# A change to a kernel

A Trainium2 kernel in raw Bass for eight cores. Each change is traced through the code before it is run; then its result is given, and at the end why.

## The reference

~~~python
import numpy as np
import jax
import jax.numpy as jnp
def _softmax(x, axis=-1):
    return jax.nn.softmax(x, axis=axis)
def _gelu(x):
    return jax.nn.gelu(x, approximate=True)
def _silu(x):
    return jax.nn.silu(x)
def _sigmoid(x):
    return jax.nn.sigmoid(x)
def _layernorm(x, axis=-1, eps=1e-5):
    m = jnp.mean(x, axis=axis, keepdims=True)
    v = jnp.var(x, axis=axis, keepdims=True)
    return (x - m) / jnp.sqrt(v + eps)
def _scatter_add(tgt, idx, src, axis=0):
    return tgt.at[idx].add(src)
def _segment_sum(src, seg, n):
    return jax.ops.segment_sum(src, seg, n)
kernel_name = 'mk_seq_preln_d1_jaxref_1024_d74f6b'
def setup_inputs(seed: int = 0):
    np.random.seed(seed)
    _w = jnp.asarray
    def _L0_attn_setup():
        import math
        import jax, jax.numpy as jnp
        import numpy as np
        HEADS = 16
        REL_WINDOW = 128
        key = jax.random.key(seed)
        k1, k2, k3, k4, k5 = jax.random.split(key, 5)
        b, s, d = (2, 2048, 1024)
        hd = d // HEADS
        R = 2 * REL_WINDOW + 1
        return {'x': jax.random.normal(k1, (b, s, d), dtype=jnp.float32), 'Wqkv': jax.random.normal(k2, (3 * d, d), dtype=jnp.float32) * (1.0 / math.sqrt(d)), 'bqkv': jax.random.normal(k3, (3 * d,), dtype=jnp.float32) * 0.02, 'Wr': jax.random.normal(k4, (R, hd), dtype=jnp.float32) * (1.0 / math.sqrt(hd)), 'br': jax.random.normal(k5, (R,), dtype=jnp.float32) * 0.02}
    _L0_attn_in = _L0_attn_setup()
    def _L0_ffn_setup():
        import jax, jax.numpy as jnp
        import numpy as np
        H_DIM, E_DIM = (1024, 512)
        N_SHARED, N_ROUTED, TOP_K = (2, 16, 4)
        B, S = (4, 2048)
        key = jax.random.key(seed)
        ks = jax.random.split(key, 6)
        sc = 1.0 / np.sqrt(H_DIM)
        ec = 1.0 / np.sqrt(E_DIM)
        return {'x': jax.random.normal(ks[0], (B, S, H_DIM), dtype=jnp.float32), 'shared_up': jax.random.uniform(ks[1], (N_SHARED, E_DIM, H_DIM), jnp.float32, -sc, sc), 'shared_down': jax.random.uniform(ks[2], (N_SHARED, H_DIM, E_DIM), jnp.float32, -ec, ec), 'routed_up': jax.random.uniform(ks[3], (N_ROUTED, E_DIM, H_DIM), jnp.float32, -sc, sc), 'routed_down': jax.random.uniform(ks[4], (N_ROUTED, H_DIM, E_DIM), jnp.float32, -ec, ec), 'router_w': jax.random.uniform(ks[5], (N_ROUTED, H_DIM), jnp.float32, -sc, sc)}
    _L0_ffn_in = _L0_ffn_setup()
    _d = {
        "L0_attn_x": _L0_attn_in["x"],
        "L0_attn_Wqkv": _L0_attn_in["Wqkv"],
        "L0_attn_bqkv": _L0_attn_in["bqkv"],
        "L0_attn_Wr": _L0_attn_in["Wr"],
        "L0_attn_br": _L0_attn_in["br"],
        "L0_ffn_shared_up": _L0_ffn_in["shared_up"],
        "L0_ffn_shared_down": _L0_ffn_in["shared_down"],
        "L0_ffn_routed_up": _L0_ffn_in["routed_up"],
        "L0_ffn_routed_down": _L0_ffn_in["routed_down"],
        "L0_ffn_router_w": _L0_ffn_in["router_w"],
    }
    _x0 = _d["L0_attn_x"]
    _d["L0_attn_x"] = jax.random.normal(jax.random.fold_in(jax.random.key(seed), 1), (4, 4096, 1024), dtype=_x0.dtype)
    del _x0
    return _d
def reference(L0_attn_x, L0_attn_Wqkv, L0_attn_bqkv, L0_attn_Wr, L0_attn_br, L0_ffn_shared_up, L0_ffn_shared_down, L0_ffn_routed_up, L0_ffn_routed_down, L0_ffn_router_w):
    def _L0_attn_ref(x, Wqkv, bqkv, Wr, br):
        import math
        import jax, jax.numpy as jnp
        import numpy as np
        HEADS = 16
        REL_WINDOW = 128
        b, s, d = x.shape
        h = HEADS
        hd = d // h
        w = REL_WINDOW
        scale = math.sqrt(d / h)
        qkv = (x @ Wqkv.T + bqkv).reshape(b, s, h, 3 * hd)
        q, k, v = jnp.split(qkv, 3, axis=-1)
        q = q.transpose(0, 2, 1, 3)
        k = k.transpose(0, 2, 1, 3)
        v = v.transpose(0, 2, 1, 3)
        content = jnp.einsum('bhik,bhjk->bhij', q, k) / scale
        idx = jnp.arange(s)
        offsets = jnp.clip(idx[None, :] - idx[:, None], -w, w) + w
        rp = jnp.einsum('bhik,rk->bhir', q, Wr) + br
        pos = jnp.take_along_axis(rp, jnp.broadcast_to(offsets, (b, h, s, s)), axis=-1)
        attn = jax.nn.softmax(content + pos, axis=-1)
        out = jnp.einsum('bhij,bhjk->bhik', attn, v)
        return out.transpose(0, 2, 1, 3).reshape(b, s, d)
    def _L0_ffn_ref(x, shared_up, shared_down, routed_up, routed_down, router_w):
        import jax, jax.numpy as jnp
        import numpy as np
        H_DIM, E_DIM = (1024, 512)
        N_SHARED, N_ROUTED, TOP_K = (2, 16, 4)
        B, S = (4, 2048)
        b, s, h = x.shape
        xt = x.reshape(-1, h)
        up_s = jnp.einsum('th,seh->tse', xt, shared_up)
        shared = jnp.einsum('tse,she->th', jax.nn.gelu(up_s, approximate=False), shared_down)
        probs = jax.nn.softmax(xt @ router_w.T, axis=-1)
        topk_p, topk_i = jax.lax.top_k(probs, TOP_K)
        gate = jnp.zeros_like(probs).at[jnp.arange(xt.shape[0])[:, None], topk_i].add(topk_p)
        up_r = jnp.einsum('th,reh->tre', xt, routed_up)
        act = jax.nn.gelu(up_r, approximate=False) * gate[:, :, None]
        routed = jnp.einsum('tre,rhe->th', act, routed_down)
        return (shared + routed).reshape(b, s, h)
    x = L0_attn_x
    x = x + _L0_attn_ref(_layernorm(x, axis=-1), L0_attn_Wqkv, L0_attn_bqkv, L0_attn_Wr, L0_attn_br)
    x = x + _L0_ffn_ref(_layernorm(x, axis=-1), L0_ffn_shared_up, L0_ffn_shared_down, L0_ffn_routed_up, L0_ffn_routed_down, L0_ffn_router_w)
    return x
~~~

## The kernel

This version passes the check below. Parts that the changes do not touch are left out, as marked.

~~~python
import contextlib
import numpy as np
import ml_dtypes
import concourse.bass as bass
import concourse.mybir as mybir
from concourse.bass_utils import run_bass_kernel_spmd
F32 = mybir.dt.float32
BF16 = mybir.dt.bfloat16
I32 = mybir.dt.int32
U32 = mybir.dt.uint32
AF = mybir.ActivationFunctionType
ALU = mybir.AluOpType
AX = mybir.AxisListType
BF = ml_dtypes.bfloat16
D, S, NQ = 1024, 4096, 2048
NE, ED = 16, 512
EPS = 1e-5
MSLACK = 24.0
NTILE = 79
SKIP = 1 << 20
GROUPS = [("k", 0), ("k", 1), ("q", 0), ("q", 1), ("k", 2), ("q", 2), ("k", 3), ("q", 3),
          ("k", 4), ("k", 5), ("k", 6), ("k", 7)]
NJ = 8 * len(GROUPS)
def projection_events():
    per_group = [4, 2, 2, 2, 2, 2, 2, 2, 4, 4, 2, 0]
    behind = [4, 3, 3, 2, 2, 2, 2, 2]
    ev, t, n = [("T", i) for i in range(4)], 4, 0
    for gi in range(len(GROUPS)):
        left = per_group[gi]
        for f in range(8):
            j = 8 * gi + f
            ev.append(("S", j))
            if left and (f % 2 == 1 or left > 4):
                ev.append(("T", t))
                t += 1
                left -= 1
            while n + (behind[n % 8] if n >= 8 else 2) <= j:
                ev.append(("N", n))
                n += 1
    return ev + [("N", m) for m in range(n, NJ)]
# ... lines 41 to 53 left out
ORDER = [chunk_order(b) for b in range(4)]
def band_parts(b, kc):
    out = []
    for qt in range(4 * b, 4 * b + 4):
        for p in range(3):
            if (qt - 1 + p) % 32 == kc:
                out.append((qt, p))
    return out
def pv_steps(n):
    out = []
    for m in (n - 3, n - 2):
        if 0 <= m < 1024 and (m + 3 if m % 32 == 0 else m + 2) == n:
            out.append(m)
    return out
def build_program():
    nc = bass.Bass("TRN2", target_bir_lowering=False)
    es = contextlib.ExitStack()
    din = lambda n, s, dt=F32: nc.dram_tensor(n, s, dt, kind="ExternalInput")
# ... lines 72 to 88 left out
    out_d = nc.dram_tensor("out", [NQ, D], F32, kind="ExternalOutput")
    k_hbm = nc.dram_tensor("k_hbm", [8, 128, S], BF16)
    q_hbm = nc.dram_tensor("q_hbm", [8, 128, NQ], BF16)
    v_hbm = nc.dram_tensor("v_hbm", [8, 128, 4160], BF16)
    aux_hbm = nc.dram_tensor("aux_hbm", [16, 34, NQ], BF16)
    rp_hbm = nc.dram_tensor("rp_hbm", [2, 8, 128, 512], BF16)
    xr_hbm = nc.dram_tensor("xr_hbm", [NQ, D], BF16)
    yk_hbm = nc.dram_tensor("yk_hbm", [NQ * 4, D], F32)
    wbf_hbm = nc.dram_tensor("wbf_hbm", [NE * 128, 8192], BF16)
    sbt = lambda n, s, dt: es.enter_context(nc.sbuf_tensor(n, s, dt))
    r1 = sbt("r1", [128, 32768], BF16)
    r2 = sbt("r2", [128, 16384], BF16)
    r3 = sbt("r3", [128, 8192], BF16)
    r4 = sbt("r4", [128, 22656], BF16)
    r7 = sbt("r7", [128, 12288], BF16)
    r8 = sbt("r8", [128, 8192], BF16)
    iden = sbt("iden_sb", [128, 128], BF16)
    idenf = sbt("idenf_sb", [128, 128], F32)
    utri = sbt("utri_sb", [128, 128], BF16)
    ones = sbt("ones_sb", [128, 128], BF16)
    brb = sbt("brb", [128, 260], F32)
    wrp = sbt("wrp", [128, 260], BF16)
    ovr = sbt("ovr_sb", [128, 2], F32)
    wrt = sbt("wrt_sb", [128, 128], BF16)
    io16 = sbt("io16_sb", [128, 16], F32)
    io80 = sbt("io80_sb", [128, 80], F32)
# ... lines 115 to 130 left out
    ps = lambda n: es.enter_context(nc.psum_tensor(n, [128, 1024], F32))
    S0, S1, PVt, MISC = ps("S0"), ps("S1"), ps("PVt"), ps("MISC")
    SC = [S0, S1]
    BANK = [S0[:, 0:512], S0[:, 512:1024], S1[:, 0:512], S1[:, 512:1024]]
    MA, MB = MISC[:, 0:512], MISC[:, 512:1024]
    MH = [MA, MB]
    def f32v(t, off, n):
        return t[:, off:off + 2 * n].bitcast(F32)
    xn_t = r1
    wk_s, wq_s, wv_s = r2[:, 0:8192], r2[:, 8192:16384], r3
    xin = [f32v(r7, 2048 * i, 1024) for i in range(3)]
    xnb = [r7[:, 6144 + 1024 * i:7168 + 1024 * i] for i in range(2)]
    kst = [r8[:, 512 * i:512 * i + 512] for i in range(4)] + [r4[:, 6144 + 512 * i:6656 + 512 * i] for i in range(4)]
    sq = [r8[:, 2048 + 512 * i:2560 + 512 * i] for i in range(6)]
    vst = [r7[:, 2048 + 2080 * i:4128 + 2080 * i] for i in range(2)]
    bvb = f32v(r8, 5152, 1024)
    wrf = r4[:, 20480:21504].bitcast(F32)
    wef = [r4[:, 21504:22016].bitcast(F32), r4[:, 22016:22528].bitcast(F32)]
    brsq = r4[:, 0:1024].bitcast(F32)
    wrsq = r4[:, 1024:1536]
    selq = r4[:, 4096:5120]
    wedge = r4[:, 5120:6144]
    eg = f32v(r4, 8192, 2048)
    nq = f32v(r4, 12288, 2048)
    hi = r4[:, 16384:18432]
    lo = r4[:, 18432:20480]
    kp = [[r2[:, p * 8192 + h * 4096:p * 8192 + (h + 1) * 4096] for h in range(2)] for p in range(2)]
    qp = [[r4[:, p * 4096 + h * 2048:p * 4096 + (h + 1) * 2048] for h in range(2)] for p in range(2)]
    vp = [r4[:, 8192 + p * 4160:8192 + (p + 1) * 4160] for p in range(2)]
    band = [r4[:, 16512 + p * 3072:16512 + (p + 1) * 3072] for p in range(2)]
    rpst = [r7[:, 0:2048], r7[:, 10240:12288]]
    pt = [r7[:, 2048 + 1024 * i:3072 + 1024 * i] for i in range(4)]
    ob = f32v(r7, 6144, 1024)
    tmp = f32v(r7, 8192, 256)
    xrs = r7[:, 9216:10240]
    h_t = [f32v(r1, 2048 * t, 1024) for t in range(16)]
    xt = [r3[:, c * 2048:(c + 1) * 2048] for c in range(4)] + [r8[:, c * 2048:(c + 1) * 2048] for c in range(4)]
    wup = [r2[:, 0:4096], r2[:, 4096:8192]]
    wdn = [r2[:, 8192:12288], r2[:, 12288:16384]]
    act = [r4[:, b * 4096:(b + 1) * 4096] for b in range(4)]
    rf = lambda off, n: f32v(r7, 2 * off, n)
    pr_ = rf(0, 256)
    mk_ = r7[:, 512:768]
    mx_ = rf(640, 128)
    ix_ = r7[:, 1536:1792].bitcast(U32)
    ixf = rf(896, 64)
    sm_ = rf(960, 64)
    oh_ = rf(1024, 1024)
    vl_ = rf(2048, 256)
    pd_ = rf(2304, 1280)
    pos = r7[:, 2 * 3584:2 * 3648].bitcast(I32)
    te_ = rf(3648, 128)
    idw = r7[:, 2 * 3776:2 * 3856].bitcast(I32)
    idf = rf(3856, 80)
    ef_ = rf(3936, 80)
    yid = r7[:, 8192:8352].bitcast(I32)
    xid = r7[:, 8352:8512].bitcast(I32)
    loi, hii = r7[:, 8512:8640].bitcast(I32), r7[:, 8640:8768].bitcast(I32)
    lob, hib = r7[:, 8768:8832], r7[:, 8832:8896]
    onlo = [r7[:, 9216 + 1536 * i:9728 + 1536 * i] for i in range(2)]
    onval = [r7[:, 9728 + 1536 * i:10368 + 1536 * i] for i in range(2)]
    onhi = [r7[:, 10368 + 1536 * i:10688 + 1536 * i] for i in range(2)]
    wb = [r3, r8, r2[:, 0:8192], r2[:, 8192:16384]]
    xd = [r4[:, 16384 + 1024 * i:17408 + 1024 * i] for i in range(6)]
    xdt = [r7[:, 2048 + 1024 * i:3072 + 1024 * i] for i in range(2)]
    ac2 = [r4[:, 512 * i:512 * i + 512] for i in range(2)]
    act_t = [r4[:, 1024 + 512 * i:1536 + 512 * i] for i in range(2)]
    yb = [f32v(r4, 2048 + 2048 * i, 1024) for i in range(5)]
    yin = [f32v(r3, 0, 4096), f32v(r8, 0, 4096), f32v(r2, 0, 4096), f32v(r2, 8192, 4096)]
    names = ("cst gcs wkl wql wvl zax ini idl eps wrm wrr xnv mvd sdd tpd xev kmm kev sqv nmm nrk nrq c1a c1b auxd axs "
             "vmm vev qkm ex pvm pvc otm epm epd rpm rpv bov st2 rs2 lxn ltm xtv xrd "
             "um gl dm dvd lgm lgr exr mkv rkm psv sto abv abm idv wcs w0l w1l "
             "tm2 xdv um2 gl2 ta2 tav dm2 ya yv fin k0l r0s r0t b0l rpf").split()
    s = {n: es.enter_context(nc.semaphore("s_" + n)) for n in names}
    many = lambda n, k: [es.enter_context(nc.semaphore(f"s_{n}{i}")) for i in range(k)]
    xl, ks, vs, kql, vpl = many("xl", 3), many("ks", 8), many("vs", 2), many("kql", 2), many("vpl", 5)
    wkp, wqp, hl = many("wkp", 8), many("wqp", 8), many("hlb", 4)
    rps, bl, xdl, wl, ys, yl = (many("rps", 2), many("bl", 2), many("xdl", 6), many("wl", 4), many("ys", 5),
                                many("yl", 4))
    events = projection_events()
    kdone = lambda gi: sum(1 for k, _ in GROUPS[:gi] if k == "k")
    qdone = lambda gi: sum(1 for k, _ in GROUPS[:gi] if k == "q")
    RPSTEP = [2, 4, 6, 8, 12, 14, 16, 18]
    EPSTEP = [5, 9]
    LNSTEP = [24, 27, 29, 31]
    RSSTEP = 22
    UORD = [(0, 0), (1, 0), (2, 0), (0, 1), (1, 1), (2, 1), (3, 0), (3, 1)]
    udone = lambda b: 4 * max(UORD.index((b, 0)), UORD.index((b, 1))) + 4
    rp0 = [s["r0s"], s["r0t"]]
    def wait_pair(E, ch):
        if ch == 0:
            E.wait_ge(s["k0l"], 16 * 8)
        else:
            E.wait_ge(kql[ch % 2], 16 * (8 + 6 * (ch // 2) if ch % 2 else 6 * (ch // 2)))
    def wait_band(E, B):
        if B == 0:
            E.wait_ge(s["b0l"], 32)
        else:
            E.wait_ge(bl[B % 2], 32 * ((B + 1) // 2))
    def wait_rp_store(E, B, g):
        if B == 0:
            E.wait_ge(rp0[g], 16)
        else:
            E.wait_ge(rps[g], 16 * B)
    tile_of = lambda j: (j % 4) * 20 + j // 4
    JOBS = [j for j in range(80) if tile_of(j) < NTILE]
    NJOB = len(JOBS)
    slot_groups = lambda d: [g for g in range(16) if 3 * g // 2 + 1 == d]
    def sync_program(E):
        def x_load(t):
            if t >= 3:
                E.wait_ge(s["xnv"], t - 2)
            E.dma_start(out=xin[t % 3], in_=x_i.ap()[t * 128:(t + 1) * 128, :]).then_inc(xl[t % 3], 16)
        for t in range(3):
            x_load(t)
        iden_all = iden[:, :]
# ... lines 247 to 255 left out
        for ev, j in events:
            if ev == "T" and j + 5 < 32:
                x_load(j + 5)
            elif ev == "S":
                kind, sl = GROUPS[j // 8]
                E.wait_ge(s["kev"], j + 1)
# ... lines 262 to 267 left out
        def rp_store(B, g):
            E.wait_ge(s["rpv"], 8 * B + 4 * g + 4)
            if B >= 2:
                wait_band(E, B - 2)
            E.dma_start(out=bass.AP(rp_hbm, ((B % 2) * 8 + 4 * g) * 65536, [[512, 128], [65536, 4], [1, 512]]),
                        in_=rpst[g].rearrange("p (a b) -> p a b", a=4)).then_inc(rps[g], 16)
        def band_load(B, g):
            wait_rp_store(E, B, g)
            if B >= 2:
                E.wait_ge(s["qkm"], 32 * (B - 1))
            E.dma_start(out=band[B % 2][:, g * 1536:(g + 1) * 1536].rearrange("p (a b) -> p a b", a=4),
                        in_=bass.AP(rp_hbm, ((B % 2) * 8 + 4 * g) * 65536 + 128,
                                    [[511, 128], [65536, 4], [1, 384]])).then_inc(bl[B % 2], 16)
        for B in range(32):
            if B + 1 < 32:
                for g in range(2):
                    rp_store(B + 1, g)
                    band_load(B + 1, g)
            if B >= 29:
                for u in range(4):
                    t = 4 * (B - 29) + u
                    E.wait_ge(s["lxn"], t + 1)
                    E.dma_start(out=xr_hbm.ap()[t * 128:(t + 1) * 128, :], in_=xrs).then_inc(s["xrd"], 16)
        for t in range(12, 16):
            E.wait_ge(s["lxn"], t + 1)
            E.dma_start(out=xr_hbm.ap()[t * 128:(t + 1) * 128, :], in_=xrs).then_inc(s["xrd"], 16)
        for i in range(5):
            E.wait_ge(ys[i], 16 * len(range(i, NJOB, 5)))
        for t in range(16):
            if t < 4:
                E.wait_ge(s["dm2"], 2 * NJOB)
            else:
                E.wait_ge(s["fin"], t - 3)
            E.dma_start(out=yin[t % 4].rearrange("p (a b) -> p a b", a=4),
                        in_=bass.AP(yk_hbm, t * 131072, [[1024, 128], [NQ * 1024, 4], [1, 1024]])).then_inc(yl[t % 4], 16)
            if t >= 2:
                E.wait_ge(s["fin"], t - 1)
# ... lines 305 to 309 left out
    def gpsimd_program(E):
# ... lines 311 to 323 left out
        E.dma_start(out=bass.AP(aux_hbm, 0, [[34 * NQ, 16], [1, 34 * NQ]]),
                    in_=bass.AP(zaux_i, 0, [[0, 16], [1, 34 * NQ]])).then_inc(s["zax"], 16)
        E.dma_start(out=wrt[:, :], in_=wrt_i.ap()).then_inc(s["zax"], 16)
# ... lines 327 to 346 left out
        def v_part(q):
            for c in range(2):
                E.wait_ge(vs[c], 16 * 2 * (q + 1))
            E.dma_start(out=vp[0][:, q * 1040:(q + 1) * 1040].rearrange("p (c n) -> p c n", c=8),
                        in_=bass.AP(v_hbm, q * 1040, [[4160, 128], [130, 8], [1, 130]])).then_inc(vpl[q], 16)
# ... lines 352 to 364 left out
        def h_load(t):
            E.dma_start(out=h_t[t], in_=x_i.ap()[t * 128:(t + 1) * 128, :]).then_inc(hl[t // 4], 16)
        def q_load(ch, h):
            p = ch % 2
            if ch >= 2:
                E.wait_ge(s["pvm"], 128 * (ch - 1))
            E.dma_start(out=qp[p][h][0:64, :], in_=q_hbm.ap()[ch, h * 64:(h + 1) * 64, :]).then_inc(kql[p], 16)
            E.dma_start(out=qp[p][h][64:98, :], in_=aux_hbm.ap()[2 * ch + h]).then_inc(kql[p], 16)
        def k_load(ch, h):
            p = ch % 2
            if ch == 1:
                E.dma_start(out=kp[p][h][64:98, :], in_=indk_i.ap()).then_inc(kql[p], 16)
            E.dma_start(out=kp[p][h][0:64, :], in_=k_hbm.ap()[ch, h * 64:(h + 1) * 64, :]).then_inc(kql[p], 16)
        def v_load(ch, half):
            o = 2080 * half
            E.dma_start(out=vp[ch % 2][:, o:o + 2080], in_=v_hbm.ap()[ch, :, o:o + 2080]).then_inc(vpl[4], 16)
        def cast(i):
            e, q = divmod(i, 4)
            E.dma_start(out=wbf_hbm.ap()[e * 128:(e + 1) * 128, q * 2048:(q + 1) * 2048],
                        in_=wall_i.ap()[(e + 2) * 128:(e + 3) * 128, q * 2048:(q + 1) * 2048]).then_inc(s["wcs"], 16)
        def shared0(q):
            E.wait_ge(s["pvm"], 128 * 7)
            E.dma_start(out=wup[q], in_=wall_i.ap()[q * 128:(q + 1) * 128, 0:4096]).then_inc(s["w0l"], 16)
# ... lines 388 to 394 left out
        jobs += [(940 + 30 * q, shared0, (q,)) for q in range(2)]
        for n, job, args in sorted(jobs, key=lambda j: j[0]):
            E.wait_ge(s["qkm"], n + 1)
            job(*args)
        E.wait_ge(s["pvm"], 1024)
        for q in range(2):
            E.dma_start(out=wdn[q], in_=wall_i.ap()[q * 128:(q + 1) * 128, 4096:8192]).then_inc(s["w1l"], 16)
        E.wait_ge(s["wcs"], 16 * 64)
        E.wait_ge(s["psv"], 1)
        last_w, last_x, last_y = E.to_reg(NE * 128 - 1), E.to_reg(NQ - 1), E.to_reg(4 * NQ - 1)
        def weights(j):
            l, t = j % 4, tile_of(JOBS[j])
            if j >= 4:
                E.wait_ge(s["dm2"], 2 * (j - 3))
            elif l < 3:
                E.wait_ge(s["um"], 32)
            else:
                E.wait_ge(s["dm"], 32)
            E.indirect_dma_start(out=wb[l][:, :], out_offset=None, in_=wbf_hbm.ap()[:, :],
                                 in_offset=bass.IndirectOffsetOnAxis(ap=idw[:, t:t + 1], axis=0),
                                 bounds_check=last_w, oob_is_err=False).then_inc(wl[l], 16)
        def rows(j):
            t = tile_of(JOBS[j])
            if j >= 6:
                E.wait_ge(s["tm2"], j - 5)
            E.indirect_dma_start(out=xd[j % 6], out_offset=None, in_=xr_hbm.ap()[:, :],
                                 in_offset=bass.IndirectOffsetOnAxis(ap=xid[:, t:t + 1], axis=0),
                                 bounds_check=last_x, oob_is_err=False).then_inc(xdl[j % 6], 16)
        def results(j):
            t = tile_of(JOBS[j])
            E.wait_ge(s["yv"], j + 1)
            E.wait_ge(s["ya"], j + 1)
            E.indirect_dma_start(out=yk_hbm.ap()[:, :],
                                 out_offset=bass.IndirectOffsetOnAxis(ap=yid[:, t:t + 1], axis=0),
                                 in_=yb[j % 5], in_offset=None, bounds_check=last_y,
                                 oob_is_err=False).then_inc(ys[j % 5], 16)
        for j in range(3):
            weights(j)
        E.wait_ge(s["xrd"], 16 * 16)
        E.wait_ge(s["idv"], 1)
        for j in range(6):
            rows(j)
        weights(3)
        for j in range(1, NJOB + 1):
            if j + 5 < NJOB:
                rows(j + 5)
            if j + 3 < NJOB:
                weights(j + 3)
            results(j - 1)
    def tensor_program(E):
        def mm(dst, lhsT, rhs, start, stop):
            return E.matmul(dst, lhsT, rhs, start=start, stop=stop, skip_group_check=True)
        E.wait_ge(s["idl"], 16)
        for kind, j in events:
            if kind == "T":
                E.wait_ge(s["xnv"], j + 1)
                if j >= 2:
                    E.wait_ge(s["xev"], j - 1)
                dst = MH[j % 2].bitcast(BF16)
                for c in range(8):
                    op = E.transpose(dst[:, c * 128:(c + 1) * 128], xnb[j % 2][:, c * 128:(c + 1) * 128], iden[:, :])
                op.then_inc(s["tpd"], 1)
            elif kind == "S":
                gk, sl = GROUPS[j // 8]
                fc = j % 8
# ... lines 460 to 464 left out
                for c in range(8):
                    op = mm(BANK[j % 4], w[:, fc * 1024 + c * 128:fc * 1024 + (c + 1) * 128],
                            xn_t[:, c * 4096 + sl * 512:c * 4096 + (sl + 1) * 512], c == 0, c == 7)
                op.then_inc(s["kmm"], 1)
                if j == 1:
                    E.wait_ge(s["wrm"], 1)
                    mm(PVt[0:32, 0:512], ones[0:64, 0:32], wrsq[0:64, :], True, True).then_inc(s["wrr"], 1)
            else:
                gi, fc = divmod(j, 8)
# ... lines 474 to 476 left out
                if fc == 0:
                    E.wait_ge(s["nrk"], kdone(gi))
                    E.wait_ge(s["nrq"], qdone(gi))
                op = mm(PVt[:, 0:512], selq[:, fc * 128:(fc + 1) * 128], sq[j % 6], fc == 0, fc == 7)
                if GROUPS[gi][0] == "q":
                    op = mm(PVt[:, 512:1024], wedge[:, fc * 128:(fc + 1) * 128], kst[j % 8], fc == 0, fc == 7)
                op.then_inc(s["nmm"], 1)
        def rp_mm(B, u):
            n = 8 * B + u
            qt, h = 4 * (B % 4) + u // 2, u % 2
            p = (B // 4) % 2
            E.wait_ge(s["rpf"], n)
            mm(MA[:, 0:257], qp[p][h][0:98, qt * 128:(qt + 1) * 128], wrp[0:98, 0:257], True, True).then_inc(s["rpm"], 1)
        E.wait_ge(s["wvl"], 64)
        for c in range(32):
# ... lines 492 to 505 left out
        def epi_mm(B, h):
            E.wait_ge(s["pvc"], B + 1)
            if 2 * B + h:
                E.wait_ge(s["epm"], 2 * B + h)
            if B >= 29:
                E.wait_ge(s["xtv"], 4 * (B - 28))
            for t in range(4):
                op = E.transpose(MB[:, t * 128:t * 128 + 65], ob[0:65, h * 512 + t * 128:h * 512 + (t + 1) * 128],
                                 idenf[0:65, 0:65])
            op.then_inc(s["otm"], 1)
        def ln_mm(t):
            E.wait_ge(s["lxn"], t + 1)
            E.wait_ge(s["epm"], 2 * (28 + t // 4) + 2)
            if t:
                E.wait_ge(s["xtv"], t)
            dst = MB.bitcast(BF16)
            for c in range(8):
                op = E.transpose(dst[:, c * 128:(c + 1) * 128], xrs[:, c * 128:(c + 1) * 128], iden[:, :])
            op.then_inc(s["ltm"], 1)
# ... lines 525 to 579 left out
        def up(b, e, cols=(0, 1, 2, 3)):
            E.wait_ge(s["xtv"], 4 * b + 4)
            for ec in cols:
                u = 4 * UORD.index((b, e)) + ec
                if u >= 4:
                    E.wait_ge(s["gl"], u - 3)
                for c in range(8):
                    op = mm(BANK[u % 4], wup[e][:, c * 512 + ec * 128:c * 512 + (ec + 1) * 128],
                            xt[c][:, b * 512:(b + 1) * 512], c == 0, c == 7)
                op.then_inc(s["um"], 1)
# ... lines 590 to 615 left out
        for b, e in UORD[5:]:
            up(b, e)
        def turn(j):
            E.wait_ge(xdl[j % 6], 16 * (j // 6 + 1))
            if j >= 2:
                E.wait_ge(s["xdv"], j - 1)
            else:
                E.wait_ge(s["idv"], 1)
            dst = MH[j % 2].bitcast(BF16)
            for c in range(8):
                op = E.transpose(dst[:, c * 128:(c + 1) * 128], xd[j % 6][:, c * 128:(c + 1) * 128], iden[:, :])
            op.then_inc(s["tm2"], 1)
        E.wait_ge(s["w1l"], 32)
        E.wait_ge(s["pvc"], 32)
        for d in range(32):
            q, half = divmod(d, 2)
            b, q = divmod(q, 4)
            if d >= 2:
                E.wait_ge(s["dvd"], d - 1)
            E.wait_ge(s["gl"], udone(b))
            for e in range(2):
                for ec in range(4):
                    op = mm(PVt[:, half * 512:(half + 1) * 512],
                            act[b][:, (e * 4 + ec) * 512 + q * 128:(e * 4 + ec) * 512 + (q + 1) * 128],
                            wdn[e][:, ec * 1024 + half * 512:ec * 1024 + (half + 1) * 512],
                            e == 0 and ec == 0, e == 1 and ec == 3)
            op.then_inc(s["dm"], 1)
            for g in slot_groups(d):
# ... lines 644 to 647 left out
                for k in range(4):
                    op = mm(MB[:, 0:160], onlo[g % 2][:, k * 128:(k + 1) * 128],
                            onval[g % 2][:, k * 160:(k + 1) * 160], g == 0 and k == 0, g == 15 and k == 3)
                op.then_inc(s["abm"], 1)
            if d == 29:
                turn(0)
                turn(1)
        def up2(j):
            E.wait_ge(s["xdv"], j + 1)
            E.wait_ge(wl[j % 4], 16 * (j // 4 + 1))
            if j >= 2:
                E.wait_ge(s["gl2"], j - 1)
            else:
                E.wait_ge(s["gl"], 32)
            for c in range(8):
                op = mm(S0[:, (j % 2) * 512:(j % 2 + 1) * 512], xdt[j % 2][:, c * 128:(c + 1) * 128],
                        wb[j % 4][:, c * 512:(c + 1) * 512], c == 0, c == 7)
            op.then_inc(s["um2"], 1)
        def turn_act(j):
            E.wait_ge(s["gl2"], j + 1)
            if j >= 2:
                E.wait_ge(s["tav"], j - 1)
            dst = S1[:, (j % 2) * 512:(j % 2) * 512 + 256].bitcast(BF16)
            for c in range(4):
                op = E.transpose(dst[:, c * 128:(c + 1) * 128], ac2[j % 2][:, c * 128:(c + 1) * 128], iden[:, :])
            op.then_inc(s["ta2"], 1)
        def down2(j):
            E.wait_ge(s["tav"], j + 1)
            for half in range(2):
                if j:
                    E.wait_ge(s["yv" if half == 0 else "ya"], j)
                elif half == 0:
                    E.wait_ge(s["dvd"], 32)
                for ec in range(4):
                    op = mm(PVt[:, half * 512:(half + 1) * 512], act_t[j % 2][:, ec * 128:(ec + 1) * 128],
                            wb[j % 4][:, 4096 + ec * 1024 + half * 512:4096 + ec * 1024 + (half + 1) * 512],
                            ec == 0, ec == 3)
                op.then_inc(s["dm2"], 1)
        up2(0)
        for j in range(NJOB):
            turn_act(j)
            if j + 1 < NJOB:
                up2(j + 1)
            if j + 2 < NJOB:
                turn(j + 2)
            down2(j)
    def vector_program(E):
        E.memset(ones[:, :], 1.0)
        E.memset(wrp[:, :], 0.0)
        E.memset(wedge, 0.0)
        E.memset(epsc[:, :], EPS)
        E.drain().then_inc(s["eps"], 1)
        def stats(t):
            E.wait_ge(xl[t % 3], 16 * (t // 3 + 1))
            if t >= 3:
                E.wait_ge(s["sdd"], t - 2)
            E.bn_stats(bst[:, 0:6], xin[t % 3][:, 0:512])
            E.bn_stats(bst[:, 6:12], xin[t % 3][:, 512:1024])
            E.drain()
            E.bn_aggr(mv[:, (t % 3) * 2:(t % 3) * 2 + 2], bst[:, 0:12])
            E.drain().then_inc(s["mvd"], 1)
        def norm(t):
            E.wait_ge(s["sdd"], t + 1)
            if t >= 2:
                E.wait_ge(s["tpd"], t - 1)
            E.reciprocal(sd[:, t % 3:t % 3 + 1], sd[:, t % 3:t % 3 + 1])
            E.drain()
            E.tensor_scalar(xnb[t % 2], xin[t % 3], mv[:, (t % 3) * 2:(t % 3) * 2 + 1], sd[:, t % 3:t % 3 + 1],
                            ALU.subtract, ALU.mult)
            E.drain().then_inc(s["xnv"], 1)
# ... lines 718 to 722 left out
        for kind, j in events:
# ... lines 724 to 752 left out
            elif j % 8 == 7 and GROUPS[j // 8][0] == "k":
                sl = GROUPS[j // 8][1]
                E.wait_ge(s["nmm"], j + 1)
                E.reduce_max(kmx[0:16, sl:sl + 1], PVt[0:16, 0:512], axis=AX.X).then_inc(s["nrk"], 1)
        def rp_add(B, u):
            n = 8 * B + u
            g, o = u // 4, (u % 4) * 512
            E.wait_ge(s["rpm"], n + 1)
            if B:
                wait_rp_store(E, B - 1, g)
            E.tensor_add(rpst[g][:, o + 128:o + 385], MA[:, 0:257], brb[:, 0:257]).then_inc(s["rpf"], 1)
            E.drain()
            E.tensor_copy(rpst[g][:, o:o + 128],
                          bass.AP(r7, (0 if g == 0 else 10240) + o + 128, [[12288, 128], [0, 128]])).then_inc(s["rpv"], 1)
        E.wait_ge(s["tpd"], 32)
        E.wait_ge(s["gcs"], 16 * 9)
# ... lines 769 to 805 left out
        def override(B):
            wait_band(E, B)
            qt, th, col = (0, 0, 0) if B % 4 == 0 else (3, 2, 1)
            for h in range(2):
                o = ((qt * 2) + h) * 384 + th * 128
                op = E.tensor_scalar(band[B % 2][:, o:o + 128], band[B % 2][:, o:o + 128], ovr[:, col:col + 1], None, ALU.mult)
            E.drain().then_inc(s["bov"], 1)
        def pv_copy(B):
            E.wait_ge(s["pvm"], 32 * (B + 1))
            if B:
                E.wait_ge(s["otm"], 2 * B)
            E.tensor_copy(ob[0:65, :], PVt[0:65, :]).then_inc(s["pvc"], 1)
        def epi(B, h):
            ch, b = divmod(B, 4)
# ... lines 820 to 835 left out
        def ln_stats(t):
            E.bn_stats(bst[:, 12:18], h_t[t][:, 0:512])
            E.bn_stats(bst[:, 18:24], h_t[t][:, 512:1024])
            E.drain()
            E.bn_aggr(mv2[:, 2 * t:2 * t + 2], bst[:, 12:24])
            E.drain().then_inc(s["st2"], 1)
        def ln_norm(t):
            E.wait_ge(s["rs2"], t // 4 + 1)
            if t:
                E.wait_ge(s["ltm"], t)
                E.wait_ge(s["xrd"], 16 * t)
            E.tensor_scalar(xrs, h_t[t], mv2[:, 2 * t:2 * t + 1], rs2[:, t:t + 1], ALU.subtract,
                            ALU.mult).then_inc(s["lxn"], 1)
        def ln_evict(t):
            E.wait_ge(s["ltm"], t + 1)
            src = MB.bitcast(BF16).rearrange("p (a b) -> p a b", a=8)
            E.tensor_copy(r3[:, :].rearrange("p (a b) -> p a b", a=4)[:, :, t * 128:(t + 1) * 128], src[:, 0:4, :])
            E.tensor_copy(r8[:, :].rearrange("p (a b) -> p a b", a=4)[:, :, t * 128:(t + 1) * 128],
                          src[:, 4:8, :]).then_inc(s["xtv"], 1)
# ... lines 855 to 940 left out
        E.drain()
        E.tensor_scalar(te_[:, 80:96], bas, 128.0, None, ALU.mult)
        E.tensor_tensor(v3(pd_, 80), bass.AP(te_.tensor, te_.offset + 64, [list(te_.ap[0]), [0, 80], [1, 16]]),
                        bass.AP(io80, 0, [[80, 128], [1, 80], [0, 16]]), ALU.is_le)
# ... lines 945 to 948 left out
        E.tensor_tensor(view(2304, [[64, 16], [16, 4], [1, 16]]), view(1024, [[64, 16], [16, 4], [1, 16]]),
                        view(2048, [[16, 16], [0, 4], [1, 16]]), ALU.mult)
        E.tensor_scalar(ef_, ef_, -1.0, None, ALU.add)
        E.drain()
        E.reduce_sum(te_[:, 0:64].rearrange("p (a b) -> p a b", b=1), v3(pd_[:, 0:1024], 64), axis=AX.X)
        E.memset(idf[:, 0:1], 0.0)
        E.tensor_tensor(idf[:, 1:80], ef_[:, 1:80], ef_[:, 0:79], ALU.is_equal)
        E.drain()
        E.tensor_copy(pos, te_[:, 0:64])
        for l in range(1, 4):
            E.memset(idf[:, 20 * l:20 * l + 1], 0.0)
        E.tensor_scalar(ef_, ef_, 128.0, pcol[:, 0:1], ALU.mult, ALU.add)
        E.drain()
        E.scalar_tensor_tensor(idf, idf, float(SKIP), ef_, ALU.mult, ALU.add)
        E.drain()
        E.tensor_copy(idw, idf)
        E.drain().then_inc(s["psv"], 1)
        pc1 = sm_[:, 32:33]
        E.tensor_scalar(pc1, pcol[:, 0:1], 1.0, None, ALU.add)
        E.tensor_scalar(hii, pos, 7, None, ALU.arith_shift_right)
        E.tensor_scalar(loi, pos, 127, None, ALU.bitwise_and)
        E.drain()
        E.tensor_copy(hib, hii)
# ... lines 972 to 974 left out
        def slot_marks(g):
            if g >= 2:
                E.wait_ge(s["abm"], g - 1)
            i = g % 2
            v4 = lambda a: a.rearrange("p (a b) -> p a b", a=4)
            E.tensor_tensor(v4(onhi[i]), bass.AP(slc, 128, [[272, 128], [0, 4], [1, 80]]),
                            bass.AP(r7, 8832 + 4 * g, [[12288, 128], [1, 4], [0, 80]]), ALU.is_equal)
            E.tensor_tensor(v4(onlo[i]), bass.AP(slc, 0, [[272, 128], [0, 4], [1, 128]]),
                            bass.AP(r7, 8768 + 4 * g, [[12288, 128], [1, 4], [0, 128]]), ALU.is_equal)
            E.drain()
            E.tensor_scalar(v4(onval[i])[:, :, 0:80], v4(onhi[i]), pc1, None, ALU.mult)
            E.tensor_tensor(v4(onval[i])[:, :, 80:160], v4(onhi[i]),
                            bass.AP(slc, 208 + 4 * g, [[272, 128], [1, 4], [0, 80]]), ALU.mult).then_inc(s["abv"], 1)
        def slot_ids():
# ... lines 989 to 993 left out
            E.drain()
            E.scalar_tensor_tensor(row, MB[:, 80:160], 128.0, e2, ALU.mult, ALU.add)
            E.drain()
            E.tensor_copy(yid, row)
            E.drain()
            E.tensor_scalar(xid, yid, SKIP + NQ - 1, None, ALU.bitwise_and)
            E.drain().then_inc(s["idv"], 1)
        def turned(j):
            E.wait_ge(s["tm2"], j + 1)
            if j >= 2:
                E.wait_ge(s["um2"], j - 1)
            E.tensor_copy(xdt[j % 2], MH[j % 2].bitcast(BF16)).then_inc(s["xdv"], 1)
        def turned_act(j):
            E.wait_ge(s["ta2"], j + 1)
            if j >= 2:
                E.wait_ge(s["dm2"], 2 * (j - 1))
            E.tensor_copy(act_t[j % 2], S1[:, (j % 2) * 512:(j % 2) * 512 + 256].bitcast(BF16)).then_inc(s["tav"], 1)
        slot_marks(0)
        slot_marks(1)
        for d in range(32):
            t, half = divmod(d, 2)
            E.wait_ge(s["dm"], d + 1)
            hv = h_t[t][:, half * 512:(half + 1) * 512]
            E.tensor_add(hv, hv, PVt[:, half * 512:(half + 1) * 512]).then_inc(s["dvd"], 1)
            for g in slot_groups(d):
                if g + 2 < 16:
                    slot_marks(g + 2)
            if d == 24:
                slot_ids()
            if d == 29:
                turned(0)
                turned(1)
        for j in range(NJOB):
            turned_act(j)
            if j + 2 < NJOB:
                turned(j + 2)
            E.wait_ge(s["dm2"], 2 * j + 1)
            if j >= 5:
                E.wait_ge(ys[j % 5], 16 * (j // 5))
            E.tensor_copy(yb[j % 5][:, 0:512], PVt[:, 0:512]).then_inc(s["yv"], 1)
        for t in range(16):
            E.wait_ge(yl[t % 4], 16 * (t // 4 + 1))
            for k in range(4):
                E.scalar_tensor_tensor(h_t[t], yin[t % 4][:, k * 1024:(k + 1) * 1024], mx_[:, 8 * t + k:8 * t + k + 1],
                                       h_t[t], ALU.mult, ALU.add)
                op = E.drain()
            op.then_inc(s["fin"], 1)
    def scalar_program(E):
        E.wait_ge(s["eps"], 1)
        def root(t):
            E.wait_ge(s["mvd"], t + 1)
            if t >= 3:
                E.wait_ge(s["xnv"], t - 2)
            E.activation(sd[:, t % 3:t % 3 + 1], mv[:, (t % 3) * 2 + 1:(t % 3) * 2 + 2], AF.Sqrt,
                         bias=epsc[:, 0:1]).then_inc(s["sdd"], 1)
        for t in range(3):
            root(t)
        for kind, j in events:
            if kind == "T":
                E.wait_ge(s["tpd"], j + 1)
                E.copy(xn_t[:, :].rearrange("p (a b) -> p a b", a=8)[:, :, j * 128:(j + 1) * 128],
                       MH[j % 2].bitcast(BF16).rearrange("p (a b) -> p a b", a=8)).then_inc(s["xev"], 1)
                if j + 3 < 32:
                    root(j + 3)
            elif kind == "S":
                gk = GROUPS[j // 8][0]
                if j == 0:
# ... lines 1061 to 1065 left out
                E.activation(kst[j % 8], BANK[j % 4], AF.Identity, bias=(bk8 if gk == "k" else bq)[:, j % 8:j % 8 + 1],
                             scale=0.125 if gk == "k" else 1.0).then_inc(s["kev"], 1)
            elif j % 8 == 7 and GROUPS[j // 8][0] == "q":
                sl = GROUPS[j // 8][1]
                E.wait_ge(s["nmm"], j + 1)
                E.activation(nq[0:16, sl * 512:(sl + 1) * 512], PVt[0:16, 0:512], AF.Sqrt)
                E.activation(eg[0:32, sl * 512:(sl + 1) * 512], PVt[0:32, 512:1024], AF.Identity,
                             bias=nsc[0:32, 2:3])
# ... lines 1074 to 1080 left out
        def rstd(t, n):
            E.wait_ge(s["st2"], t + n)
            v = mv2[:, :].rearrange("p (a b) -> p a b", b=2)[:, t:t + n, 1:2]
            r = rs2[:, t:t + n].rearrange("p (a b) -> p a b", b=1)
            E.activation(r, v, AF.Ln, bias=epsc[:, 0:1])
            E.drain()
            E.activation(r, r, AF.Exp, scale=-0.5).then_inc(s["rs2"], 1)
# ... lines 1088 to 1097 left out
        def gelu(b, e):
            for ec in range(4):
                u = 4 * UORD.index((b, e)) + ec
                E.wait_ge(s["um"], u + 1)
                E.activation(act[b][:, (e * 4 + ec) * 512:(e * 4 + ec + 1) * 512], BANK[u % 4], AF.Gelu).then_inc(s["gl"], 1)
        gelu(0, 0)
        rstd(12, 4)
# ... lines 1105 to 1107 left out
        E.activation(pr_, pr_, AF.Exp).then_inc(s["exr"], 1)
        for b, e in UORD[3:]:
            gelu(b, e)
        def gelu2(j):
            E.wait_ge(s["um2"], j + 1)
            if j >= 2:
                E.wait_ge(s["ta2"], j - 1)
            E.activation(ac2[j % 2], S0[:, (j % 2) * 512:(j % 2 + 1) * 512], AF.Gelu).then_inc(s["gl2"], 1)
        gelu2(0)
        for j in range(NJOB):
            if j + 1 < NJOB:
                gelu2(j + 1)
            E.wait_ge(s["dm2"], 2 * j + 2)
            if j >= 5:
                E.wait_ge(ys[j % 5], 16 * (j // 5))
            E.copy(yb[j % 5][:, 512:1024], PVt[:, 512:1024]).then_inc(s["ya"], 1)
    with nc.Block() as block:
        block.sync(sync_program)
        block.gpsimd(gpsimd_program)
        block.tensor(tensor_program)
        block.vector(vector_program)
        block.scalar(scalar_program)
    es.close()
    return nc
_CACHE = {}
def _prep_core_inputs(inputs, c):
    b, qh = c // 2, c % 2
    if "shared" not in _CACHE:
        W = np.asarray(inputs["L0_attn_Wqkv"], np.float32).reshape(16, 3, 64, 1024)
        lay = lambda w: np.ascontiguousarray(w.reshape(1024, 8, 128).transpose(2, 1, 0).reshape(128, 8192))
        layf = lambda w: np.ascontiguousarray(w.reshape(8, 128, 8, 128).transpose(3, 0, 2, 1).reshape(128, 8192))
        bqkv = np.asarray(inputs["L0_attn_bqkv"], np.float32).reshape(16, 3, 64)
        Wr = np.asarray(inputs["L0_attn_Wr"], np.float32)
        br = np.asarray(inputs["L0_attn_br"], np.float32)
        wr = np.concatenate([np.repeat(Wr[0:1], 128, 0), Wr, np.repeat(Wr[256:257], 127, 0)], axis=0).T
        brp = np.concatenate([np.repeat(br[0:1], 128), br, np.repeat(br[256:257], 127)])[None, :]
        wea, web = np.zeros((128, 256), np.float32), np.zeros((128, 256), np.float32)
        selq = np.zeros((128, 1024), BF)
        for p in range(8):
            for h in range(2):
                rows = slice(h * 64, (h + 1) * 64)
                wea[rows, p * 32 + 2 * p + h] = Wr[256]
                wea[rows, p * 32 + 16 + 2 * p + h] = Wr[0]
                web[rows, p * 32 + 16 + 2 * p + h] = Wr[256]
                selq[rows, p * 128 + 2 * p + h] = 1.0
        bea, beb = np.zeros((32, 1), np.float32), np.zeros((32, 1), np.float32)
        bea[0:16], bea[16:32], beb[16:32] = br[256], br[0], br[256]
# ... lines 1155 to 1193 left out
_NC = None
def kernel(**inputs):
    global _NC
    in_maps = [_prep_core_inputs(inputs, c) for c in range(8)]
    if _NC is None:
        _NC = build_program()
# ... lines 1200 to 1208 left out
~~~

## The check

Each version is built for the chip and then run in the instruction-level simulator with its race detector on. The run must end, and the outputs must be finite and agree with the reference within bounds. A version can fail by a data race, a semaphore race, a deadlock, NaN or inf, wrong values, a read of memory that it has not written, or a refusal by the build. The simulator fills memory that was never written with NaN and refuses most reads of bytes that still belong to an earlier tile.

## Change 1, to the kernel above

~~~diff
--- before.py
+++ after.py
@@ -102,6 +102,7 @@
     r4 = sbt("r4", [128, 22656], BF16)
     r7 = sbt("r7", [128, 12288], BF16)
     r8 = sbt("r8", [128, 8192], BF16)
+    r9 = sbt("r9", [128, 2048], BF16)
     iden = sbt("iden_sb", [128, 128], BF16)
     idenf = sbt("idenf_sb", [128, 128], F32)
     utri = sbt("utri_sb", [128, 128], BF16)
@@ -180,22 +181,22 @@
     pd_ = rf(2304, 1280)
     pos = r7[:, 2 * 3584:2 * 3648].bitcast(I32)
     te_ = rf(3648, 128)
-    idw = r7[:, 2 * 3776:2 * 3856].bitcast(I32)
+    idw = r7[:, 0:160].bitcast(I32)
     idf = rf(3856, 80)
     ef_ = rf(3936, 80)
-    yid = r7[:, 8192:8352].bitcast(I32)
-    xid = r7[:, 8352:8512].bitcast(I32)
+    yid = r7[:, 160:320].bitcast(I32)
+    xid = r7[:, 320:480].bitcast(I32)
     loi, hii = r7[:, 8512:8640].bitcast(I32), r7[:, 8640:8768].bitcast(I32)
     lob, hib = r7[:, 8768:8832], r7[:, 8832:8896]
     onlo = [r7[:, 9216 + 1536 * i:9728 + 1536 * i] for i in range(2)]
     onval = [r7[:, 9728 + 1536 * i:10368 + 1536 * i] for i in range(2)]
     onhi = [r7[:, 10368 + 1536 * i:10688 + 1536 * i] for i in range(2)]
-    wb = [r3, r8, r2[:, 0:8192], r2[:, 8192:16384]]
+    wb = [r3, r8, r2[:, 0:8192], r2[:, 8192:16384], r7[:, 4096:12288], r4[:, 8192:16384]]
     xd = [r4[:, 16384 + 1024 * i:17408 + 1024 * i] for i in range(6)]
-    xdt = [r7[:, 2048 + 1024 * i:3072 + 1024 * i] for i in range(2)]
+    xdt = [r7[:, 2048:3072], r7[:, 3072:4096], r7[:, 1024:2048]]
     ac2 = [r4[:, 512 * i:512 * i + 512] for i in range(2)]
     act_t = [r4[:, 1024 + 512 * i:1536 + 512 * i] for i in range(2)]
-    yb = [f32v(r4, 2048 + 2048 * i, 1024) for i in range(5)]
+    yb = [f32v(r4, 2048, 1024), f32v(r4, 4096, 1024), f32v(r4, 6144, 1024), f32v(r9, 0, 1024)]
     yin = [f32v(r3, 0, 4096), f32v(r8, 0, 4096), f32v(r2, 0, 4096), f32v(r2, 8192, 4096)]
     names = ("cst gcs wkl wql wvl zax ini idl eps wrm wrr xnv mvd sdd tpd xev kmm kev sqv nmm nrk nrq c1a c1b auxd axs "
              "vmm vev qkm ex pvm pvc otm epm epd rpm rpv bov st2 rs2 lxn ltm xtv xrd "
@@ -205,7 +206,7 @@
     many = lambda n, k: [es.enter_context(nc.semaphore(f"s_{n}{i}")) for i in range(k)]
     xl, ks, vs, kql, vpl = many("xl", 3), many("ks", 8), many("vs", 2), many("kql", 2), many("vpl", 5)
     wkp, wqp, hl = many("wkp", 8), many("wqp", 8), many("hlb", 4)
-    rps, bl, xdl, wl, ys, yl = (many("rps", 2), many("bl", 2), many("xdl", 6), many("wl", 4), many("ys", 5),
+    rps, bl, xdl, wl, ys, yl = (many("rps", 2), many("bl", 2), many("xdl", 6), many("wl", 6), many("ys", 4),
                                 many("yl", 4))
     events = projection_events()
     kdone = lambda gi: sum(1 for k, _ in GROUPS[:gi] if k == "k")
@@ -232,9 +233,9 @@
             E.wait_ge(rp0[g], 16)
         else:
             E.wait_ge(rps[g], 16 * B)
-    tile_of = lambda j: (j % 4) * 20 + j // 4
-    JOBS = [j for j in range(80) if tile_of(j) < NTILE]
-    NJOB = len(JOBS)
+    LISTS = [0, 14, 27, 40, 53, 66]
+    tile_of = lambda j: LISTS[j % 6] + j // 6
+    NJOB = NTILE
     slot_groups = lambda d: [g for g in range(16) if 3 * g // 2 + 1 == d]
     def sync_program(E):
         def x_load(t):
@@ -291,8 +292,8 @@
         for t in range(12, 16):
             E.wait_ge(s["lxn"], t + 1)
             E.dma_start(out=xr_hbm.ap()[t * 128:(t + 1) * 128, :], in_=xrs).then_inc(s["xrd"], 16)
-        for i in range(5):
-            E.wait_ge(ys[i], 16 * len(range(i, NJOB, 5)))
+        for i in range(4):
+            E.wait_ge(ys[i], 16 * len(range(i, NJOB, 4)))
         for t in range(16):
             if t < 4:
                 E.wait_ge(s["dm2"], 2 * NJOB)
@@ -403,43 +404,48 @@
         E.wait_ge(s["psv"], 1)
         last_w, last_x, last_y = E.to_reg(NE * 128 - 1), E.to_reg(NQ - 1), E.to_reg(4 * NQ - 1)
         def weights(j):
-            l, t = j % 4, tile_of(JOBS[j])
-            if j >= 4:
-                E.wait_ge(s["dm2"], 2 * (j - 3))
+            l, t = j % 6, tile_of(j)
+            if j >= 6:
+                E.wait_ge(s["dm2"], 2 * (j - 5))
             elif l < 3:
                 E.wait_ge(s["um"], 32)
+            elif l == 4:
+                E.wait_ge(s["idv"], 1)
             else:
                 E.wait_ge(s["dm"], 32)
             E.indirect_dma_start(out=wb[l][:, :], out_offset=None, in_=wbf_hbm.ap()[:, :],
                                  in_offset=bass.IndirectOffsetOnAxis(ap=idw[:, t:t + 1], axis=0),
                                  bounds_check=last_w, oob_is_err=False).then_inc(wl[l], 16)
         def rows(j):
-            t = tile_of(JOBS[j])
+            t = tile_of(j)
             if j >= 6:
                 E.wait_ge(s["tm2"], j - 5)
             E.indirect_dma_start(out=xd[j % 6], out_offset=None, in_=xr_hbm.ap()[:, :],
                                  in_offset=bass.IndirectOffsetOnAxis(ap=xid[:, t:t + 1], axis=0),
                                  bounds_check=last_x, oob_is_err=False).then_inc(xdl[j % 6], 16)
         def results(j):
-            t = tile_of(JOBS[j])
+            t = tile_of(j)
             E.wait_ge(s["yv"], j + 1)
             E.wait_ge(s["ya"], j + 1)
             E.indirect_dma_start(out=yk_hbm.ap()[:, :],
                                  out_offset=bass.IndirectOffsetOnAxis(ap=yid[:, t:t + 1], axis=0),
-                                 in_=yb[j % 5], in_offset=None, bounds_check=last_y,
-                                 oob_is_err=False).then_inc(ys[j % 5], 16)
+                                 in_=yb[j % 4], in_offset=None, bounds_check=last_y,
+                                 oob_is_err=False).then_inc(ys[j % 4], 16)
         for j in range(3):
             weights(j)
         E.wait_ge(s["xrd"], 16 * 16)
         E.wait_ge(s["idv"], 1)
         for j in range(6):
             rows(j)
-        weights(3)
+        for j in (4, 3, 5):
+            weights(j)
+        rows(6)
+        rows(7)
         for j in range(1, NJOB + 1):
+            if j + 7 < NJOB:
+                rows(j + 7)
             if j + 5 < NJOB:
-                rows(j + 5)
-            if j + 3 < NJOB:
-                weights(j + 3)
+                weights(j + 5)
             results(j - 1)
     def tensor_program(E):
         def mm(dst, lhsT, rhs, start, stop):
@@ -654,14 +660,14 @@
                 turn(1)
         def up2(j):
             E.wait_ge(s["xdv"], j + 1)
-            E.wait_ge(wl[j % 4], 16 * (j // 4 + 1))
+            E.wait_ge(wl[j % 6], 16 * (j // 6 + 1))
             if j >= 2:
                 E.wait_ge(s["gl2"], j - 1)
             else:
                 E.wait_ge(s["gl"], 32)
             for c in range(8):
-                op = mm(S0[:, (j % 2) * 512:(j % 2 + 1) * 512], xdt[j % 2][:, c * 128:(c + 1) * 128],
-                        wb[j % 4][:, c * 512:(c + 1) * 512], c == 0, c == 7)
+                op = mm(S0[:, (j % 2) * 512:(j % 2 + 1) * 512], xdt[j % 3][:, c * 128:(c + 1) * 128],
+                        wb[j % 6][:, c * 512:(c + 1) * 512], c == 0, c == 7)
             op.then_inc(s["um2"], 1)
         def turn_act(j):
             E.wait_ge(s["gl2"], j + 1)
@@ -680,16 +686,19 @@
                     E.wait_ge(s["dvd"], 32)
                 for ec in range(4):
                     op = mm(PVt[:, half * 512:(half + 1) * 512], act_t[j % 2][:, ec * 128:(ec + 1) * 128],
-                            wb[j % 4][:, 4096 + ec * 1024 + half * 512:4096 + ec * 1024 + (half + 1) * 512],
+                            wb[j % 6][:, 4096 + ec * 1024 + half * 512:4096 + ec * 1024 + (half + 1) * 512],
                             ec == 0, ec == 3)
                 op.then_inc(s["dm2"], 1)
+        turn(2)
         up2(0)
+        turn(3)
+        up2(1)
         for j in range(NJOB):
             turn_act(j)
-            if j + 1 < NJOB:
-                up2(j + 1)
             if j + 2 < NJOB:
-                turn(j + 2)
+                up2(j + 2)
+            if j + 4 < NJOB:
+                turn(j + 4)
             down2(j)
     def vector_program(E):
         E.memset(ones[:, :], 1.0)
@@ -955,8 +964,8 @@
         E.tensor_tensor(idf[:, 1:80], ef_[:, 1:80], ef_[:, 0:79], ALU.is_equal)
         E.drain()
         E.tensor_copy(pos, te_[:, 0:64])
-        for l in range(1, 4):
-            E.memset(idf[:, 20 * l:20 * l + 1], 0.0)
+        for l in LISTS[1:]:
+            E.memset(idf[:, l:l + 1], 0.0)
         E.tensor_scalar(ef_, ef_, 128.0, pcol[:, 0:1], ALU.mult, ALU.add)
         E.drain()
         E.scalar_tensor_tensor(idf, idf, float(SKIP), ef_, ALU.mult, ALU.add)
@@ -1000,9 +1009,9 @@
             E.drain().then_inc(s["idv"], 1)
         def turned(j):
             E.wait_ge(s["tm2"], j + 1)
-            if j >= 2:
-                E.wait_ge(s["um2"], j - 1)
-            E.tensor_copy(xdt[j % 2], MH[j % 2].bitcast(BF16)).then_inc(s["xdv"], 1)
+            if j >= 3:
+                E.wait_ge(s["um2"], j - 2)
+            E.tensor_copy(xdt[j % 3], MH[j % 2].bitcast(BF16)).then_inc(s["xdv"], 1)
         def turned_act(j):
             E.wait_ge(s["ta2"], j + 1)
             if j >= 2:
@@ -1023,14 +1032,16 @@
             if d == 29:
                 turned(0)
                 turned(1)
+        turned(2)
+        turned(3)
         for j in range(NJOB):
             turned_act(j)
-            if j + 2 < NJOB:
-                turned(j + 2)
+            if j + 4 < NJOB:
+                turned(j + 4)
             E.wait_ge(s["dm2"], 2 * j + 1)
-            if j >= 5:
-                E.wait_ge(ys[j % 5], 16 * (j // 5))
-            E.tensor_copy(yb[j % 5][:, 0:512], PVt[:, 0:512]).then_inc(s["yv"], 1)
+            if j >= 4:
+                E.wait_ge(ys[j % 4], 16 * (j // 4))
+            E.tensor_copy(yb[j % 4][:, 0:512], PVt[:, 0:512]).then_inc(s["yv"], 1)
         for t in range(16):
             E.wait_ge(yl[t % 4], 16 * (t // 4 + 1))
             for k in range(4):
@@ -1114,13 +1125,14 @@
                 E.wait_ge(s["ta2"], j - 1)
             E.activation(ac2[j % 2], S0[:, (j % 2) * 512:(j % 2 + 1) * 512], AF.Gelu).then_inc(s["gl2"], 1)
         gelu2(0)
+        gelu2(1)
         for j in range(NJOB):
-            if j + 1 < NJOB:
-                gelu2(j + 1)
+            if j + 2 < NJOB:
+                gelu2(j + 2)
             E.wait_ge(s["dm2"], 2 * j + 2)
-            if j >= 5:
-                E.wait_ge(ys[j % 5], 16 * (j // 5))
-            E.copy(yb[j % 5][:, 512:1024], PVt[:, 512:1024]).then_inc(s["ya"], 1)
+            if j >= 4:
+                E.wait_ge(ys[j % 4], 16 * (j // 4))
+            E.copy(yb[j % 4][:, 512:1024], PVt[:, 512:1024]).then_inc(s["ya"], 1)
     with nc.Block() as block:
         block.sync(sync_program)
         block.gpsimd(gpsimd_program)
~~~

### Trace

1. Hunks in order.
 - New SBUF tensor `r9` [128, 2048] BF16.
 - `idw`, `yid`, `xid` move to `r7[:, 0:480]`. `wb` grows to six with `r7[:, 4096:12288]` and `r4[:, 8192:16384]`. `xdt` grows to three with `r7[:, 1024:2048]`. `yb` shrinks to four, the last in `r9`.
 - Semaphores: `wl` 6, `ys` 4.
 - `LISTS` replaces the four lists of 20; `NJOB = NTILE`.
 - Sync: final `ys` waits modulo 4.
 - Pool: `weights` runs modulo 6, `rows` eight ahead, `results` modulo 4.
 - Tensor: `up2` runs two ahead, `turn` four ahead.
 - Vector: `idf` memsets at the `LISTS` starts, `turned` modulo 3, `yb` modulo 4.
 - Scalar: `gelu2` two ahead, `yb` modulo 4.

2. Space. `r9` costs 4096 bytes per partition. The printed tensors with it: r1 65536, r2 32768, r3 16384, r4 45312, r7 24576, r8 16384 and r9 4096 give 205056. The printed small ones (iden 256, idenf 512, utri 256, ones 256, brb 1040, wrp 520, ovr 8, wrt 256, io16 64, io80 320) add 3488, so 208544. The Trainium skill's SBUF page gives about 208 KiB usable, which leaves about 4,300 bytes. Declarations at lines 115 to 130 are left out, so the total cannot be formed. The names visible from there, such as `bst`, `mv`, `mv2`, `rs2`, `slc`, `sd` and `pcol`, are small, and nothing printed shows an overflow.

3. Job lists. `tile_of(j) = LISTS[j % 6] + j // 6`. List 0 takes j = 0, 6, ..., 78, which is 14 tiles, 0 to 13. The other lists take 13 each: 14–26, 27–39, 40–52, 53–65, 66–78. All 79 tiles occur once. A weight load is skipped by `SKIP` when the expert equals that of the previous tile; that previous tile is job j-6, in the same buffer `j % 6`. List starts are forced to load by `E.memset(idf[:, l:l + 1], 0.0)` for 14, 27, 40, 53, 66, and index 0 by its own memset. Both lie between drains. The lists are consistent.

4. Does the new prologue deadlock? PE has turn(0) and turn(1) at d = 29, then turn(2) (xdv ≥ 1), up2(0), turn(3) (xdv ≥ 2), up2(1). Vector has turned(0) and turned(1) at d = 29, then turned(2) (tm2 ≥ 3) and turned(3) (tm2 ≥ 4, um2 ≥ 1 from up2(0)). Scalar has gelu2(0) and gelu2(1) on um2 1 and 2. PE at j = 0: turn_act(0) needs gl2 ≥ 1; up2(2) needs xdv ≥ 3, gl2 ≥ 1 and `wl[2]`; turn(4) needs xdv ≥ 3; down2(0) needs tav ≥ 1. Vector: turned_act(0), then turned(4) with tm2 ≥ 5, um2 ≥ 2, then dm2 ≥ 1. Each wait is fed by earlier work.

5. Pool order. rows(0..5), then weights 4 on `idv`, 3 and 5 on dm ≥ 32, then rows(6) on tm2 ≥ 1 and rows(7) on tm2 ≥ 2. PE reaches dm = 32 needing only rows 0 and 1, already issued. Loop j = 1: rows(8) needs tm2 ≥ 3, which is turn(2); weights(6) needs dm2 ≥ 2, which is down2(0), needing no later Pool work; then results(0). Middle, j = 40: rows(47) needs tm2 ≥ 42, turn(41), issued by PE in iteration 37; weights(45) needs dm2 ≥ 80, down2(39); then results(39). Vector's store for job 40 waits `ys[0]` ≥ 160, ten results, the last being job 36. At j = 79 only results(78) is left. No cycle appears.

6. PSUM and small buffers in the loop. up2(j+2) writes S0 half `j % 2` after gl2 ≥ j+1, so gelu2(j) has read it. gelu2(j+2) overwrites `ac2[j % 2]` after ta2 ≥ j+1, so turn_act(j) has read it. turn(j+4) writes `MH[j % 2]` after xdv ≥ j+3, so turned(j+2) has read it. turned(j) writes `xdt[j % 3]` after um2 ≥ j-2, so up2(j-3) is complete. All are ordered.

7. New weight buffers. `wb[5]` is act[2] and act[3], last read by the shared down matmuls; dm ≥ 32 covers them. `wb[4]`, r7 4096:12288, covers `vl_`, `pd_`, `pos`, `te_`, `idf`, `ef_`, `loi`, `hii`, `lob`, `hib`, the marks and `xrs`. `slot_groups(23)` holds the last group, 15, and `slot_ids()` runs at d = 24 reading the finished MB sums, so the marks are consumed. Its drained `idv` precedes the load, and xrd ≥ 256 precedes it in Pool's queue. The indices needed later are now below 480, outside it. Part of `slot_ids` is left out; the printed tail ends in a drain before the increment.

8. Index moves. `idw` at 0:160 and `yid`, `xid` at 160:480 overlap `pr_`, r7 0:512. Does anything read `pr_` afterwards? The Scalar Exp on `pr_` raises `exr`, and the remaining uses fall in left-out Vector lines; the printed lines after the `idw` copy do not name `pr_`. Nothing shown is damaged.

9. Third `xdt`: `r7[:, 1024:2048]`. Which names live there? `rf(off, n)` is r7 from 2·off for 2n columns. So `mx_ = rf(640, 128)` is 1280:1536, `ix_` is 1536:1792, `ixf` is 1792:1920 and `sm_` is 1920:2048. Part of `oh_` starts only at 2048. Is any of these still alive once turned(2) writes? `pc1 = sm_[:, 32:33]` is last read by slot_marks(15), before d = 24 on the same engine, so it is dead. `mx_` is different: the final loop reads `mx_[:, 8 * t + k:8 * t + k + 1]` as the multiplier of `yin[t % 4]`, for t = 0..15 and k = 0..3, after every job.

10. Following that read. turned(2) does `E.tensor_copy(xdt[2], MH[0]...)`, 1024 bf16 columns over r7 1024:2048, which includes all 256 columns of `mx_`. The same happens for j = 5, 8, ..., 77. No printed line rewrites `mx_` between turned(77) and the `fin` loop, and no copy of the gates is taken under another name. Formerly `xdt` covered only 2048:4096, so `mx_` survived. The final sum therefore multiplies the expert outputs by pairs of transposed bf16 activations read as fp32.

11. Could this be a race or a NaN instead? The writer of `xdt[2]` and the reader of `mx_` are both Vector; drains in each later `fin` step and the long chain through um2, dm2 and yl separate them, so the order is settled and simply wrong. The bit patterns have the high bf16 half of a normalised activation, whose exponent is ordinary, so the fp32 values are finite, of magnitude around one. Skipped padding rows leave older contents of `xd`, as far as shown also finite.

12. Four `yb` buffers. `r9` is written in both halves by `yv` and `ya` before results(3) reads it. Reuse at j = 4 waits `ys[0]` ≥ 16, the completion of result 0. Sync's last waits count `range(i, 79, 4)`: 20, 20, 20, 19. These agree.

13. Weighing: the pipeline waits close, so the run should end. The gates at r7 1280:1536 are certainly overwritten by the third `xdt` on every schedule, and the routed contribution is scaled by normalised activations instead of top-4 probabilities. The expected outcome is finite output far from the reference. The lesser risks are unseen SBUF bytes and the left-out readers of `pr_`.

Verdict before the run: it gives wrong values (chance of passing: 3 in 100).

### Result

The version gave wrong values.

~~~text
output 0 (4, 4096, 1024): relative error 3.685e-01 (under 2e-2 is asked for); farthest at (2, 2758, 426): -3.9372687339782715 for -0.38835859298706055
~~~

## Trying a fix

Steps 9 and 10 found this fault: the finite -3.937 against -0.388 and relative error 3.685e-01 fit gates in `mx_`, r7 1280:1536, overwritten by `xdt[2]`, r7 1024:2048. The repair needs 1024 adjacent columns outside `mx_` and the indices; moving `yid` and `xid` frees 256:1280.

~~~diff
--- before.py
+++ after.py
@@ -185,6 +185,6 @@
     idf = rf(3856, 80)
     ef_ = rf(3936, 80)
-    yid = r7[:, 160:320].bitcast(I32)
-    xid = r7[:, 320:480].bitcast(I32)
+    yid = r7[:, 1536:1696].bitcast(I32)
+    xid = r7[:, 1696:1856].bitcast(I32)
     loi, hii = r7[:, 8512:8640].bitcast(I32), r7[:, 8640:8768].bitcast(I32)
     lob, hib = r7[:, 8768:8832], r7[:, 8832:8896]
@@ -194,5 +194,5 @@
     wb = [r3, r8, r2[:, 0:8192], r2[:, 8192:16384], r7[:, 4096:12288], r4[:, 8192:16384]]
     xd = [r4[:, 16384 + 1024 * i:17408 + 1024 * i] for i in range(6)]
-    xdt = [r7[:, 2048:3072], r7[:, 3072:4096], r7[:, 1024:2048]]
+    xdt = [r7[:, 2048:3072], r7[:, 3072:4096], r7[:, 256:1280]]
     ac2 = [r4[:, 512 * i:512 * i + 512] for i in range(2)]
     act_t = [r4[:, 1024 + 512 * i:1536 + 512 * i] for i in range(2)]
~~~

`idw` keeps 0:160, `xdt[2]` ends at 1280, `mx_` keeps 1280:1536, and the row indices take 1536:1856, below `pc1` at 1984. SBUF use does not grow. The row indices now replace `ix_` and half of `ixf`, likely dead when `slot_ids` runs, though part of it is left out. The columns 256:1280 held routing scratch, likely dead by turned(2). A hidden reader is the main risk, and a small one. Chance of passing: 88 in 100.

The patched version passed the check.

The pass bears out the cause: `mx_` keeps its columns and the output agrees with the reference. The patch cures the overwrite; it adds no wait and gives up no buffer or overlap. The forecast guessed at left-out lines when it called `ix_`, `ixf` and the scratch under 256:1280 likely dead; the pass supports that for the check's input. The forecast's phrase that 256:1280 held routing scratch is too wide: the printed routing views there are the upper half of `pr_`, 256:512, and `mk_`, 512:768, and no printed routing view names 768:1280. The two moves were run only together, and the patched version was not run on a chip.

## Why change 1 failed

A buffer may be overwritten only after the last read of the value that it holds. Here both accesses are Vector's, in program order, so no wait can restore a value once it is overwritten. The earlier `xdt`, confined to 2048:4096, left the gates intact until the `fin` loop. A chip would be harmed likewise, since the overwrite is in program order.

The trace in hindsight. The verdict before the run was right, and steps 9 and 10 decided it. Recounted: 205056 + 3488 = 208544 bytes, about 4,300 below the usable space of about 208 KiB; 14 + 5 × 13 = 79 tiles; final `ys` counts 20, 20, 20, 19. The failing run ended with finite output, which settles the doubts on space, deadlock and finiteness for that input. The pass adds that the pipeline of `turn`, `up2` and `gelu2`, the lists and the six weight buffers give right values there.

Step 8 (readers of `pr_`), step 7 (part of `slot_ids`) and step 2 (lines 115 to 130) rested on left-out lines. The patched version still keeps `idw` at 0:160, over part of `pr_`, and passes, so no harm from that placement shows. `yid` and `xid` at 160:480 were never run without the faulty `xdt`. Step 11's finiteness of the padding rows was partly a guess.

The new place of `yid` and `xid`, 1536:1856, leaves `pc1` at 1984:1986 alone. The third `xdt` at 256:1280 is first written by `turned(2)`, after the loop over d has ended.

To carry over. When a pipeline gains a buffer carved out of a shared region, convert every named view there to the same columns and look for the last read of each, including reads in a closing loop far below.
